# A change to a kernel

A Trainium2 kernel in raw Bass. Each change is traced through the code before it is run; then its result is given, and at the end why.

## The inputs

From the reference program:

~~~python
kernel_name = 'mk_perceiver_d1_seqx_r2_cd80c0'
~~~

The reference program's inputs, by name, type and shape:

~~~text
x: float32 [2, 128, 1024]
ctx_1024: float32 [2, 2048, 512]
mask_BxS2_bf1: bool [2, 2048]
L0_xattn_Wq: float32 [1024, 2048]
L0_xattn_Wk: float32 [512, 1024]
L0_xattn_Wv: float32 [512, 1024]
L0_xattn_Wo: float32 [2048, 1024]
L0_attn_mask: int32 [2, 1, 1024]
L0_attn_in_proj_w: float32 [8512, 1024]
L0_attn_conv_w: float32 [4352, 1, 4]
L0_attn_conv_b: float32 [4352]
L0_attn_A_log: float32 [64]
L0_attn_dt_bias: float32 [64]
L0_attn_D: float32 [64]
L0_attn_norm_w: float32 [4096]
L0_attn_out_proj_w: float32 [1024, 4096]
L0_ffn_gate_w: float32 [16, 1024]
L0_ffn_w1: float32 [16, 1408, 1024]
L0_ffn_w2: float32 [16, 1024, 704]
L0_ffn_shared_w1: float32 [2816, 1024]
L0_ffn_shared_w2: float32 [1024, 1408]
~~~

## The kernel

This version passes the check below. Parts that the changes do not touch are left out, as marked.

~~~python
from contextlib import ExitStack
import concourse.bass as bass
from concourse import mybir
ALU = mybir.AluOpType
ACT = mybir.ActivationFunctionType
AX = mybir.AxisListType
F32 = mybir.dt.float32
F32R = mybir.dt.float32r
U8 = mybir.dt.uint8
P = 128
BATCH, SEQ, DM = 2, 128, 1024
KD = DM // P
TOK = BATCH * SEQ
# ... lines 14 to 29 left out
HALF = 512
QUADS = (0, 2, 1, 3)
class Chain:
    def __init__(self, eng, sem, base=0):
        self.eng, self.sem, self.base, self.n = eng, sem, base, 0
# ... lines 35 to 47 left out
        mm = pe.matmul(out, sl, mh, start=False, stop=last and i == n - 1)
    return mm
def by_quad(row):
    return row.rearrange("p (a k h) -> p a k h", a=4, k=KD)
def blocks_by_quad(row):
    return row.rearrange("p (k a h) -> p a k h", a=4, k=KD)
def layernorm_block(nc, sems, round_, t, load_ahead, used_up=()):
    chain, var_ready, std_ready, xn_ready, turned, hi_written, lo_written = sems
    two, four = 2 * round_, 4 * round_
    with nc.Block() as block:
# ... lines 58 to 65 left out
        def _(dve):
# ... lines 67 to 77 left out
            for b in range(BATCH):
                for g in range(2):
                    n = 2 * b + g
                    dve.wait_ge(hi_written, four + n + 1)
                    bank = t.bank[n][:, :].rearrange("p (k s) -> p k s", k=4)
                    at = (slice(None), slice(4 * g, 4 * g + 4), slice(b * SEQ, (b + 1) * SEQ))
                    dve.tensor_tensor(t.xn_lo[at], bank, t.xn_hi[at].bitcast(F32),
                                      ALU.subtract).then_inc(lo_written, 1)
        @block.scalar
        def _(act):
# ... lines 88 to 91 left out
            for b in range(BATCH):
                for g in range(2):
                    n = 2 * b + g
                    act.wait_ge(turned, four + n + 1)
                    bank = t.bank[n][:, :].rearrange("p (k s) -> p k s", k=4)
                    act.activation(t.xn_hi[:, 4 * g:4 * g + 4, b * SEQ:(b + 1) * SEQ], bank,
                                   ACT.Copy).then_inc(hi_written, 1)
        @block.tensor
        def _(pe):
            for b in range(BATCH):
                pe.wait_ge(xn_ready, two + b + 1)
                for g in range(2):
                    for k in range(4):
                        at = (4 * g + k) * P
                        mm = pe.transpose(t.bank[2 * b + g][:, k * P:(k + 1) * P],
                                          t.xn[:, b, at:at + P], t.ident[:, :])
                    mm.then_inc(turned, 1)
def attention_block(nc, sem, x, ctx_in, mask, Wq, Wk, Wv, Wo, t, a):
# ... lines 110 to 132 left out
        sem(n) for n in ("scores_filled", "scores_read", "max_done", "negmax_ready", "exp_done"))
# ... lines 134 to 137 left out
    OUT = [t.bank[0], t.bank[1]]
    PVB = t.bank[2]
    A = [t.bank[3], t.bank[4], t.bank[5]]
    J = [t.bank[6], t.bank[7]]
# ... lines 142 to 150 left out
    def wq_split(u, hi):
        n = u % 3
        if n == 2:
            return (a.w_hi if hi else a.w_lo)[:, :]
        return (a.v_hi if hi else a.v_lo)[:, 4 * n:4 * n + 4, :].rearrange("p i d -> p (i d)")
    def wo_split(u, hi):
        if u == 2 * HEADS - 1:
            return (a.wv_hi if hi else a.wv_lo)[:, :, :, :].rearrange("p k j d -> p (k j d)")
        return (a.w_hi if hi else a.w_lo)[:, :]
    def values(i, n, hi):
        if i < SB // 2:
            return (a.v_hi if hi else a.v_lo)[:, i:i + n, :]
        return (t.xn_hi if hi else t.xn_lo)[:, i - SB // 2:i - SB // 2 + n, :]
# ... lines 164 to 167 left out
    with nc.Block() as block:
        @block.sync
        def _(sp):
# ... lines 171 to 181 left out
            def load_wq(u):
# ... lines 183 to 187 left out
                sp.dma_start(wq_rows(u).rearrange("p (k n) -> p k n", k=KD), src).then_inc(wq_loaded[u % 4], 16)
# ... lines 189 to 284 left out
        def _(act):
# ... lines 286 to 368 left out
            for n in range(4):
                act.wait_ge(ln_turned, n + 1)
                b, g = n // 2, n % 2
                act.activation(t.xn_hi[:, 4 * g:4 * g + 4, b * SEQ:(b + 1) * SEQ],
# ... lines 373 to 431 left out
        def _(dve):
            c_mask, c_ln = Chain(dve, chain), Chain(dve, ln_chain)
            def ready_mask(b):
# ... lines 435 to 437 left out
                c_mask.link(dve.tensor_reduce(a.any_valid[:, b:b + 1], a.mask_bias[:, :], AX.X, ALU.max))
                c_mask.link(dve.tensor_scalar(a.mask_bias[:, :], a.mask_bias[:, :], 1.0, -MASKED,
                                              ALU.subtract, ALU.mult))
            def lo_ctx(b, i):
                dve.wait_ge(ctx_hi, SB * b + i + 1)
                at = (slice(None), slice(None), slice(i * P, (i + 1) * P))
# ... lines 444 to 455 left out
            def lo_k(h, chunks=range(CH)):
                for c in chunks:
                    dve.wait_ge(k_hi, CH * h + c + 1)
                    at = slice(c * HALF, (c + 1) * HALF)
# ... lines 460 to 468 left out
            def scores(h, ot_of=None):
                for j in range(2):
                    for ch in range(CH):
                        u = j * CH + ch
                        dve.wait_ge(scores_filled, 2 * CH * h + u + 1)
                        at = slice(ch * HALF, (ch + 1) * HALF)
                        dve.tensor_tensor_reduce(out=a.p[:, j, at], in0=A[u % 3][:, :], in1=a.mask_bias[:, at],
                                                 scale=1.0, scalar=LOWEST, op0=ALU.add, op1=ALU.max,
# ... lines 477 to 480 left out
                    dve.tensor_reduce(a.rowmax[:, j:j + 1], a.chunkmax[:, j * CH:(j + 1) * CH], AX.X,
# ... lines 482 to 506 left out
            def add_out(b):
                dve.wait_ge(out_filled, 2 * KVH * (b + 1))
                for n in range(2):
                    at = slice(n * HALF, (n + 1) * HALF)
                    dve.tensor_tensor(t.x_res[:, b, at], OUT[n][:, :], t.x_res[:, b, at], ALU.add).then_inc(out_read, 1)
# ... lines 512 to 524 left out
            def ln_low():
                for n in range(4):
                    dve.wait_ge(ln_hi, n + 1)
                    b, g = n // 2, n % 2
                    at = (slice(None), slice(4 * g, 4 * g + 4), slice(b * SEQ, (b + 1) * SEQ))
                    dve.tensor_tensor(t.xn_lo[at], LNB[n][:, :].rearrange("p (k s) -> p k s", k=4),
                                      t.xn_hi[at].bitcast(F32), ALU.subtract).then_inc(ln_lo, 1)
# ... lines 532 to 599 left out
        def _(pe):
# ... lines 601 to 612 left out
            def project_k(h, chunks=range(CH)):
                pe.wait_ge(wk_lo, h + 1)
                for c in chunks:
# ... lines 616 to 627 left out
                    at = slice(c * HALF, (c + 1) * HALF)
# ... lines 629 to 631 left out
            def project_q(u):
# ... lines 633 to 638 left out
                ks = [slice(k * HD, (k + 1) * HD) for k in range(KD)]
                split3(pe, J[u % 2][:, 0:TOK], [((wh[:, ks[k]], wl[:, ks[k]]), (t.xn_hi[:, k, :], t.xn_lo[:, k, :]))
                                                for k in range(KD)], True, True).then_inc(q_filled, 1)
            def project_v(p, f):
# ... lines 643 to 653 left out
                for q in range(2):
                    at = slice((2 * f + q) * P, (2 * f + q + 1) * P)
# ... lines 656 to 660 left out
            def scores(h, between=None):
                pe.wait_ge(k_lo, CH * h + CH)
                pe.wait_ge(q_lo, h + 1)
                for j in range(2):
                    for c in range(CH):
# ... lines 666 to 671 left out
                        at = slice(c * HALF, (c + 1) * HALF)
# ... lines 673 to 698 left out
            def weigh_values(h, between=None, turning=False):
# ... lines 700 to 707 left out
                ds = slice(h % 2 * HD, (h % 2 + 1) * HD)
                for r in range(GR):
# ... lines 710 to 713 left out
                    for q in range(2):
                        i, at = 2 * r + q, slice(q * 2 * SEQ, (q + 1) * 2 * SEQ)
# ... lines 716 to 723 left out
            def project_out(h, j):
# ... lines 725 to 729 left out
                at = slice(j * SEQ, (j + 1) * SEQ)
                for n in range(2):
                    ws = slice(n * HALF, (n + 1) * HALF)
# ... lines 733 to 761 left out
                        turn_ctx(1, i)
                        if i == 8:
                            project_out(first, 1)
                    weigh_values(second, between=lambda: [turn_ctx(1, i) for i in range(SB - 2, SB)])
                    project_k(after)
                elif after < HEADS:
                    project_k(after, range(2))
                    project_out(first, 1)
                    project_k(after, (2,))
                    weigh_values(second, between=lambda: project_k(after, (3,)))
                else:
                    weigh_values(second, between=lambda: project_out(first, 1))
                if after < HEADS:
                    for f in range(FILLS):
                        project_v(p + 1, f)
                        if f == 1:
                            project_out(second, 0)
                        if f == 4:
                            project_out(second, 1)
                else:
                    project_out(second, 0)
                    project_out(second, 1)
def project(pe, t, f, out, w, s):
# ... lines 785 to 790 stand in the diff
        for h in range(2):
            at = slice(h * HALF, (h + 1) * HALF)
            mm = split3(pe, t.bank[2 * b + h][:, :],
                        [((hi[:, rows], lo[:, rows]), (f.w_hi[:, s, 2, at], f.w_lo[:, s, 2, at]))], first, last)
    return mm
def load_head_tiles(sp, m, in_proj):
    r0 = 2 * INTER
    for w, (r, n) in enumerate(((r0, P), (r0 + P, P), (r0 + 2 * P, SSM_H))):
        sp.dma_start(m.head_rows[0:n, w, :], in_proj[r:r + n, :]).then_inc(m.head_tiles[w], 16)
def load_mixer_vectors(sp, m, conv_w, conv_b, A_log, dt_bias, D, norm_w):
    done = m.vectors_loaded
    sp.dma_start(m.vec_rows[:, 2 * P:6 * P], conv_w.rearrange("(i p) o k -> i (p o k)", p=P)).then_inc(done, 16)
    sp.dma_start(m.vec_rows[:, P:2 * P], conv_b.rearrange("(i p) -> i p", p=P)).then_inc(done, 16)
    sp.dma_start(m.vec_rows[0:XB, 0:P], norm_w.rearrange("(i p) -> i p", p=P)).then_inc(done, 16)
    sp.dma_start(m.dtb[:, :], bc(dt_bias.rearrange("(a h) -> a h", a=1), 0, P)).then_inc(done, 16)
    sp.dma_start(m.alog[:, :], bc(A_log.rearrange("(a h) -> a h", a=1), 0, P)).then_inc(done, 16)
    sp.dma_start(m.drow[:, :], bc(D.rearrange("(a h) -> a h", a=1), 0, P)).then_inc(done, 16)
def mixer_load_rows(sp, m, in_proj, i, w, s):
    for a in QUADS:
        src = in_proj[bass.ds(i * P + (0 if w else INTER), P), a * 2 * P:(a + 1) * 2 * P]
        sp.dma_start(m.nat[a * Q:(a + 1) * Q, s, w, :].rearrange("p (b h) -> p b h", b=4),
                     src.rearrange("(b o) h -> o b h", o=Q)).then_inc(m.rows_loaded[w][s], 16)
def mixer_head_block(nc, sem, in_proj, t, m):
    nat, wh, wl = m.head_nat, m.w_hi, m.w_lo
# ... lines 815 to 822 left out
    with nc.Block() as block:
# ... lines 824 to 835 left out
        def _(act):
# ... lines 837 to 839 left out
            for q in range(5):
                act.wait_ge(turned, q + 1)
                w, half = q // 2, q % 2
                act.activation(wh[:, 0, w, half * HALF:(half + 1) * HALF], t.bank[q][:, :],
                               ACT.Copy).then_inc(hi_w, 1)
            act.wait_ge(padded, 1)
            for n in range(2):
# ... lines 847 to 849 left out
                act.activation(m.xpad[:, :, 3:3 + SEQ], t.bank[5 + n][:, 0:TOK].rearrange("p (b s) -> p b s", b=BATCH),
# ... lines 851 to 864 left out
        def _(dve):
            c = Chain(dve, chain)
            dve.wait_ge(vectors_turned, 1)
            columns = t.bank[6][:, 0:XB + 5 * (XB + 2)]
# ... lines 869 to 871 left out
            for j in range(2):
                half = slice(j * HP, (j + 1) * HP)
# ... lines 874 to 876 left out
            for q in range(5):
                dve.wait_ge(hi_w, q + 1)
                w, half = q // 2, q % 2
                at = (slice(None), 0, w, slice(half * HALF, (half + 1) * HALF))
                dve.tensor_tensor(wl[at], t.bank[q][:, :], wh[at].bitcast(F32), ALU.subtract).then_inc(lo_w, 1)
            dve.wait_ge(projected, 3)
            dve.tensor_copy(m.dtT[:, :], t.bank[7][0:SSM_H, 0:TOK]).then_inc(dtT_ready, 1)
            for n in range(2):
# ... lines 885 to 890 left out
                dve.scalar_tensor_tensor(m.bc[:, n, :], m.th[:, :], 1.0, m.z[:, :], ALU.add,
                                         ALU.mult).then_inc(bc_ready, 1)
            dve.wait_ge(projected, 4)
            c.link(dve.tensor_tensor(m.zdt[:, :, :], t.bank[1][:, 0:2 * SSM_H].rearrange("p (b h) -> p b h", b=BATCH),
                                     bc(m.dtb[:, :].rearrange("p (a h) -> p a h", a=1), 1, BATCH), ALU.add))
            dve.scalar_tensor_tensor(m.nabs[:, :, :], m.zdt[:, :, :], -1.0, m.zdt[:, :, :], ALU.mult, ALU.min).then_inc(zdt_ready, 1)
            dve.wait_ge(exp_dt, 1)
            dve.tensor_scalar(m.w_dt[:, :, :], m.e_dt[:, :, :], 1.0, None, ALU.add).then_inc(w_ready, 1)
# ... lines 899 to 901 left out
            c.link(dve.tensor_tensor(m.d_dt[:, :, :], m.d_dt[:, :, :], m.is0[:, :, :], ALU.add))
# ... lines 903 to 907 left out
            c.link(dve.tensor_tensor(m.d_dt[:, :, :], m.d_dt[:, :, :], m.is0[:, :, :], ALU.add))
            c.link(dve.scalar_tensor_tensor(m.zdt[:, :, :], m.zdt[:, :, :], 0.0, m.d_dt[:, :, :], ALU.max, ALU.add))
# ... lines 910 to 917 left out
            c.link(dve.scalar_tensor_tensor(m.gm[:, :, :], t.bank[0][:, 0:TOK].rearrange("p (b s) -> p b s", b=BATCH),
# ... lines 919 to 921 left out
        def _(pe):
            pe.wait_ge(m.vectors_loaded, 16 * 6)
            pe.transpose(t.bank[6][:, 0:XB], m.vec_rows[0:XB, 0:P], t.ident[0:XB, 0:XB])
            for k in range(5):
                at = XB + k * (XB + 2)
                rows = m.vec_rows[:, P:2 * P] if k == 0 else m.vec_rows[:, 2 * P:].rearrange("i (p k) -> i k p", k=4)[:, k - 1, :]
                mm = pe.transpose(t.bank[6][:, at:at + XB + 2], rows, t.ident[0:XB + 2, 0:XB + 2])
            mm.then_inc(vectors_turned, 1)
            for w in range(3):
                n = SSM_H if w == 2 else P
                pe.wait_ge(arranged, w + 1)
                for half in range(1 if w == 2 else 2):
                    blocks = KD if w == 2 else 4
                    for r in range(blocks):
                        k = 4 * half + r
                        mm = pe.transpose(t.bank[2 * w + half][:, r * n:(r + 1) * n],
# ... lines 938 to 940 left out
            for w in range(2):
                pe.wait_ge(lo_w, 2 * w + 2)
                ks = [slice(k * P, (k + 1) * P) for k in range(KD)]
                split3(pe, t.bank[5 + w][:, 0:TOK], [((wh[:, 0, w, ks[k]], wl[:, 0, w, ks[k]]),
                                                       (t.xn_hi[:, k, :], t.xn_lo[:, k, :])) for k in range(KD)],
                       True, True).then_inc(projected, 1)
            pe.wait_ge(lo_w, 5)
            hs = [slice(k * SSM_H, (k + 1) * SSM_H) for k in range(KD)]
            split3(pe, t.bank[7][0:SSM_H, 0:TOK],
                   [((wh[:, 0, 2, hs[k]], wl[:, 0, 2, hs[k]]), (t.xn_hi[:, k, :], t.xn_lo[:, k, :]))
                    for k in range(KD)], True, True).then_inc(projected, 1)
            pe.wait_ge(dtT_ready, 1)
            for b in range(BATCH):
                mm = pe.transpose(t.bank[1][:, b * SSM_H:(b + 1) * SSM_H], m.dtT[:, b * SEQ:(b + 1) * SEQ],
# ... lines 955 to 957 left out
            for b in range(BATCH):
                at = slice(b * SEQ, (b + 1) * SEQ)
                mm = pe.matmul(t.bank[0][:, at], m.bc[:, 0, at], m.bc[:, 1, at], start=True, stop=True)
            mm.then_inc(g_filled, 1)
CONV_LINKS = 3 * BATCH
def conv(dve, chain, base, t, m, i, done):
    def col(k):
        return m.convw[:, bass.ds(i, 1), k:k + 1].rearrange("p a k -> p (a k)")
    for k in range(4):
        for b in range(BATCH):
            z, x = m.z[:, b * SEQ:(b + 1) * SEQ], m.xpad[:, b, k:k + SEQ]
            if k:
                dve.wait_ge(chain, base + (BATCH * (k - 1) + b + 1))
                ins = dve.scalar_tensor_tensor(z, x, col(k), z, ALU.mult, ALU.add)
            else:
                ins = dve.tensor_scalar(z, x, col(0), m.convb[:, bass.ds(i, 1)], ALU.mult, ALU.add)
# ... lines 974 to 976 left out
def mixer_block(nc, sem, in_proj, out_proj, t, m, f, gate_w, sw1, sw2):
    SBK, YBK, XBK, GBK = t.bank[4], t.bank[5], t.bank[6], t.bank[7]
    TANH_X, YV, YG = XBK[:, TOK:2 * TOK], YBK[:, TOK:2 * TOK], GBK[:, TOK:2 * TOK]
# ... lines 980 to 987 left out
    gate_filled, tanh_g, sg_ready, y_filled, y_ready, yg_ready, squared, sq_added = (
        sem("mix_" + n) for n in ("gate", "tanhg", "sg", "y", "yready", "yg", "squared", "sqadded"))
# ... lines 990 to 994 left out
    with nc.Block() as block:
        @block.sync
        def _(sp):
# ... lines 998 to 1005 left out
            def load_cols(i):
                if i < STEPS:
# ... lines 1008 to 1010 left out
                    sp.dma_start(m.nat_c[:, i % 2, :].rearrange("p (h i) -> p h i", h=KD), src).then_inc(cols_loaded[i % 2], 16)
# ... lines 1012 to 1027 left out
        def _(pool):
# ... lines 1029 to 1034 left out
            def split_gate(i):
                pool.wait_ge(hi_gate, i + 1)
                pool.tensor_tensor(m.w_lo[:, i % 2, 1, :], m.wt[:, 1, :], m.w_hi[:, i % 2, 1, :].bitcast(F32),
# ... lines 1038 to 1044 left out
            def add_squares(i):
# ... lines 1046 to 1048 left out
                pool.tensor_tensor(m.sumsq[:, :], m.sumsq[:, :], m.sq[:, :], ALU.add).then_inc(sq_added, 1)
# ... lines 1050 to 1061 left out
        def _(act):
            def high_x(i):
# ... lines 1064 to 1066 left out
                act.activation(m.w_hi[:, i % 2, 0, :], m.wt[:, 0, :], ACT.Copy).then_inc(hi_x, 1)
            def high_gate(i):
                act.wait_ge(turned_gate, i + 1)
                if i >= 2:
                    act.wait_ge(gate_filled, i - 1)
                act.activation(m.w_hi[:, i % 2, 1, :], m.wt[:, 1, :], ACT.Copy).then_inc(hi_gate, 1)
            def high_cols(i, half):
                act.wait_ge(cols_turned, 2 * i + half + 1)
                act.activation(m.w_hi[:, i % 2, 2, half * HALF:(half + 1) * HALF], SBK[:, :], ACT.Copy).then_inc(hi_cols, 1)
# ... lines 1076 to 1082 left out
            def step(i):
# ... lines 1084 to 1087 left out
                else:
                    act.wait_ge(f.up_turned, 1)
                    act.wait_ge(gate_filled, STEPS - 1)
# ... lines 1091 to 1093 left out
                elif i + 2 == STEPS:
                    act.wait_ge(f.gate_turned, 1)
# ... lines 1096 to 1102 left out
                act.wait_ge(gate_filled, i + 1)
                act.activation(m.thg[:, :], GBK[:, 0:TOK], ACT.Tanh, scale=0.5).then_inc(tanh_g, 1)
# ... lines 1105 to 1119 left out
            act.wait_ge(f.gate_turned, 2)
# ... lines 1121 to 1125 left out
            act.wait_ge(gate_filled, STEPS)
            high(act, f, At(1), 1).then_inc(f.up_hi, 1)
        @block.vector
        def _(dve):
            def turn_x(i):
# ... lines 1131 to 1133 left out
                dve.transpose(m.wt[:, 0, :].rearrange("p (k b o) -> p b k o", k=KD, b=4),
                              m.nat[:, i % 2, 0, :].rearrange("p (b k h) -> p b k h", b=4, k=KD)).then_inc(turned_x, 1)
            def turn_gate(i):
# ... lines 1137 to 1139 left out
                dve.transpose(m.wt[:, 1, :].rearrange("p (k b o) -> p b k o", k=KD, b=4),
                              m.nat[:, i % 2, 1, :].rearrange("p (b k h) -> p b k h", b=4, k=KD)).then_inc(turned_gate, 1)
            def split_x(i):
                dve.wait_ge(hi_x, i + 1)
                dve.tensor_tensor(m.w_lo[:, i % 2, 0, :], m.wt[:, 0, :], m.w_hi[:, i % 2, 0, :].bitcast(F32),
                                  ALU.subtract).then_inc(lo_x, 1)
            def split_cols(i, half):
                at = (slice(None), i % 2, 2, slice(half * HALF, (half + 1) * HALF))
                dve.wait_ge(hi_cols, 2 * i + half + 1)
                dve.tensor_tensor(m.w_lo[at], SBK[:, :], m.w_hi[at].bitcast(F32), ALU.subtract).then_inc(lo_cols, 1)
            def convolve(i):
                dve.wait_ge(tapped, i + 1)
                for late in range(1, 4):
# ... lines 1153 to 1155 left out
                    dve.scalar_tensor_tensor(z, by_batch(XBK[:, 0:TOK])[:, :, 0:SEQ - late], m.convw[:, i, 3 - late:4 - late], z,
                                             ALU.mult, ALU.add).then_inc(conved, 1)
            def make_x(i):
                dve.wait_ge(tanh_x, i + 1)
                dve.scalar_tensor_tensor(m.xs[:, i % 2, :], TANH_X, 1.0, m.z[:, :], ALU.add, ALU.mult).then_inc(xs_ready, 1)
            def step(i):
                dve.wait_ge(xt_filled, i + 1)
                for j in range(2):
                    at = slice(j * HP, (j + 1) * HP)
# ... lines 1165 to 1174 left out
                elif i + 2 == STEPS:
                    dve.wait_ge(f.rows_loaded[0], 64)
                    turn_row_tile(dve, f, At(0), 0).then_inc(f.gate_turned, 1)
# ... lines 1178 to 1184 left out
                elif i + 2 == STEPS:
                    dve.wait_ge(f.gate_hi, 1)
                    low(dve, f, At(0), 0).then_inc(f.gate_lo, 1)
                else:
                    dve.wait_ge(f.rows_loaded[1], 64)
                    dve.wait_ge(lo_x, STEPS)
                    turn_row_tile(dve, f, At(1), 0).then_inc(f.gate_turned, 1)
                dve.wait_ge(tanh_g, i + 1)
                dve.scalar_tensor_tensor(m.sg[:, :], m.thg[:, :], 1.0, GBK[:, 0:TOK], ALU.add, ALU.mult).then_inc(sg_ready, 1)
                dve.wait_ge(y_filled, i + 1)
                dve.scalar_tensor_tensor(YV, m.xs[:, i % 2, :], m.dcol[:, i:i + 1], YBK[:, 0:TOK], ALU.mult,
                                         ALU.add).then_inc(y_ready, 1)
# ... lines 1197 to 1217 left out
            low(dve, f, At(1), 0).then_inc(f.gate_lo, 1)
# ... lines 1219 to 1221 left out
        def _(pe):
            def project_x(i):
# ... lines 1224 to 1226 left out
                project(pe, t, m, XBK[:, 0:TOK], 0, i % 2).then_inc(x_filled, 1)
            def project_gate(i):
# ... lines 1229 to 1231 left out
                project(pe, t, m, GBK[:, 0:TOK], 1, i % 2).then_inc(gate_filled, 1)
# ... lines 1233 to 1293 left out
class At:
    def __init__(self, phase, r=None):
        self.phase, self.r = phase, r
        self.par, self.slot = phase % 2, phase % NAT
        self.j, self.chunk = phase % JB, phase % JB // 4
    def times(self, per_step, plus):
        base = per_step * self.phase + plus
        return base if self.r is None else self.r * (per_step * GROUP * JB) + base
    def after(self, n):
        return At(self.phase + n, self.r)
# ... lines 1304 to 1322 left out
def has(at, ahead):
    return at.r is not None or 0 <= at.phase + ahead < STEPS
# ... lines 1325 to 1345 left out
def turn_row_tile(dve, f, at, w):
    to = f.wt[:, at.par, w, :].rearrange("p (k b o) -> p b k o", k=KD, b=4)
    for e in range(2):
        n = 4 * w + 2 * e if at.shared() else 4 * e + 2 * w
        ins = dve.transpose(to[:, 2 * e:2 * e + 2], f.nat[:, at.slot, n:n + 2, :].rearrange("p c (k h) -> p c k h", k=KD))
    return ins
def turn_col_tile(dve, f, at):
    jj = at.j % 4
    return dve.transpose(f.wt[:, at.par, 2, :].rearrange("p (b h) -> p b h", h=Q), f.cols[at.chunk][:, :, jj * Q:(jj + 1) * Q])
def high(act, f, at, w):
    return act.activation(f.w_hi[:, at.par, w, :], f.wt[:, at.par, w, :], ACT.Copy)
def low(eng, f, at, w):
    return eng.tensor_tensor(f.w_lo[:, at.par, w, :], f.wt[:, at.par, w, :], f.w_hi[:, at.par, w, :].bitcast(F32), ALU.subtract)
def ffn_block(nc, sem, w1, w2, sw1, sw2, out, t, f, r):
    gate_turned, up_turned, cols_turned = f.gate_turned, f.up_turned, sem("ffn_cols_turned")
    gate_hi, up_hi, cols_hi = f.gate_hi, f.up_hi, sem("ffn_cols_hi")
    gate_lo, up_lo, cols_lo = f.gate_lo, f.up_lo, sem("ffn_cols_lo")
    x_added, chain, var_ready, std_ready, xn_ready, turned, xn_hi, xn_lo = (
        sem("fln_" + x) for x in ("added", "chain", "var", "std", "xn", "turned", "hi", "lo"))
    gw_turned, gw_copied, gw_ready, made, logits_filled, logit_read, max_ready, exp_done = (
        sem("rt_" + x) for x in ("gwturned", "gwcopied", "gw", "made", "logits", "logit", "max", "exp"))
    comb_ready, comb_turned, combT_hi, combT_lo, spread, spread_read = (
        sem("rt_" + x) for x in ("comb", "cturned", "cThi", "cTlo", "spread", "sread"))
# ... lines 1369 to 1374 stand in the diff
    LEAD = 2
    def silu_of(at):
        return GBK[at.par][:, TOK:2 * TOK]
    def act_of(at):
        return UBK[at.par][:, TOK:2 * TOK]
    with nc.Block() as block:
        @block.sync
        def _(sp):
            def body(at):
                new = at.after(NAT)
                if at.r is None and at.phase < 0 or not has(at, NAT):
                    return
                sp.wait_ge(up_turned, at.times(1, 1))
                if new.shared():
                    ffn_load_shared_rows(sp, f, sw1, new.j)
                else:
                    ffn_load_rows(sp, f, new.slot, w1, new.pair() - 1, new.j)
                if new.j % 4 == 0:
                    if new.shared():
                        sp.wait_ge(turned, 4)
                        sp.wait_ge(made, ALL_MADE)
                        ffn_load_shared_cols(sp, f, new.chunk, sw2)
                    else:
                        sp.wait_ge(cols_turned, at.times(1, -3))
# ... lines 1399 to 1405 left out
        def _(pool):
            def lo(at, w, hi_done, lo_done):
                pool.wait_ge(hi_done, at.times(1, 1))
                low(pool, f, at, w).then_inc(lo_done, 1)
            def body(at):
                if has(at, 2):
                    lo(at.after(2), 1, up_hi, up_lo)
                if has(at, 1):
                    lo(at.after(1), 2, cols_hi, cols_lo)
            lo(At(1), 1, up_hi, up_lo)
            pool.wait_ge(gw_copied, 2)
            pool.tensor_tensor(r.gw[:, :, 1, :], r.gwt[:, :, :], r.gw[:, :, 0, :].bitcast(F32), ALU.subtract).then_inc(gw_ready, 1)
            pool.memset(r.comb[:, 0:1, :], 1.0).then_inc(made, 1)
            pool.memset(r.sel_f[:, :, :], 0.0).then_inc(made, 1)
            pool.memset(r.ltri[:, :, :], 1.0).then_inc(made, 1)
            pool.wait_ge(made, 3)
            pool.affine_select(out=r.ltri[:, :, :], in_=r.ltri[:, :, :], compare_op=ALU.is_gt, fill=0.0, base=0,
                               pattern=[[1, EXPERTS], [-1, EXPERTS]], channel_multiplier=0).then_inc(made, 1)
            for half in range(2):
                view = r.sel_f[:, :, half * HP:(half + 1) * HP]
                pool.affine_select(out=view, in_=view, compare_op=ALU.not_equal, fill=1.0, base=-half,
                                   pattern=[[-2, PAIRS], [0, HP]], channel_multiplier=1).then_inc(made, 1)
            pool.wait_ge(made, 6)
            pool.tensor_copy(r.sel[:, :, :], r.sel_f[:, :, :]).then_inc(made, 2)
            lo(At(0), 2, cols_hi, cols_lo)
            over_steps(pool, LEAD, body, 0)
        @block.scalar
        def _(act):
            def hi(at, w, turned, hi_done, used):
                act.wait_ge(turned, at.times(1, 1))
                if has(at, -2):
# ... lines 1437 to 1446 stand in the diff
                    act.wait_ge(summed, at.times(1, -1))
                act.activation(f.a_hi[:, at.par, :], act_of(at), ACT.Copy).then_inc(act_hi, 1)
            def body(at):
                if has(at, 2):
                    hi(at.after(2), 0, gate_turned, gate_hi, gate_filled)
                if has(at, 0):
                    act_high(at)
                if at.r is None and at.phase == 1:
                    weigh_experts()
                if at.r is None and at.phase == TURN_AT + 1:
                    act.wait_ge(comb_turned, 1)
                    act.activation(r.combT_hi[:, :], GBK[TURN_AT % 2][0:EXPERTS, 0:TOK], ACT.Copy).then_inc(combT_hi, 1)
                if at.r is None and 0 <= at.phase - SPREAD_AT - 1 < 2:
                    keep_spread(at.phase - SPREAD_AT - 1)
                if has(at, 2):
                    hi(at.after(2), 1, up_turned, up_hi, up_filled)
                if has(at, 1):
                    silu(at.after(1))
                    hi(at.after(1), 2, cols_turned, cols_hi, summed)
            def weigh_experts():
                act.wait_ge(max_ready, 1)
                for b in range(BATCH):
                    act.activation(r.prob[:, b, :], r.logit[:, b, :], ACT.Exp, bias=r.negmax[:, b:b + 1],
                                   accum_out=r.psum[:, b:b + 1]).then_inc(exp_done, 1)
            def keep_spread(n):
                for v, bank in enumerate((GBK[(SPREAD_AT + n) % 2], UBK[(SPREAD_AT + n) % 2])):
                    act.wait_ge(spread, 2 * n + v + 1)
                    first = 4 * n + 2 * v + 1
                    act.activation(r.comb[:, first:first + 2, :], bank[:, :].rearrange("p (a s) -> p a s", a=2),
                                   ACT.Copy).then_inc(spread_read, 1)
            def high_xn(b, g):
                act.wait_ge(turned, 2 * b + g + 1)
                bank = t.bank[2 * b + g][:, :].rearrange("p (k s) -> p k s", k=4)
                act.activation(t.xn_hi[:, 4 * g:4 * g + 4, b * SEQ:(b + 1) * SEQ], bank, ACT.Copy).then_inc(xn_hi, 1)
# ... lines 1481 to 1484 left out
            gw_bank = GBK[0][:, 0:KD * EXPERTS].rearrange("p (k e) -> p k e", k=KD)
            act.activation(r.gw[:, :, 0, :], gw_bank, ACT.Copy).then_inc(gw_copied, 1)
            act.activation(r.gwt[:, :, :], gw_bank, ACT.Copy).then_inc(gw_copied, 1)
            deviation(0)
            high_xn(0, 0)
            deviation(1)
            high_xn(0, 1)
            high_xn(1, 0)
            high_xn(1, 1)
            silu(At(0))
            hi(At(0), 2, cols_turned, cols_hi, summed)
            over_steps(act, LEAD, body, 0)
        @block.vector
        def _(dve):
            def turn_rows(at, w, split, done):
                if has(at, -2):
                    dve.wait_ge(split, at.times(1, -1))
                dve.wait_ge(f.rows_loaded[at.slot], at.rows_landed())
                turn_row_tile(dve, f, at, w).then_inc(done, 1)
            def turn_cols(at):
                if has(at, -2):
                    dve.wait_ge(cols_lo, at.times(1, -1))
                dve.wait_ge(f.cols_loaded[at.chunk], at.cols_landed())
                turn_col_tile(dve, f, at).then_inc(cols_turned, 1)
# ... lines 1509 to 1522 stand in the diff
                dve.tensor_tensor(f.a_lo[:, at.par, :], act_of(at), f.a_hi[:, at.par, :].bitcast(F32),
# ... lines 1524 to 1534 stand in the diff
                if has(at, 2):
                    gate_low(at.after(2))
                if has(at, 0):
                    act_low(at)
                if at.r is None and at.phase == 0:
                    read_logits()
                if at.r is None and at.phase in (1, 3):
                    compare(at.phase // 2)
                if at.r is None and at.phase in (2, 4):
                    choose(at.phase // 2 - 1)
                if at.r is None and at.phase == TURN_AT + 1:
                    dve.wait_ge(combT_hi, 1)
                    dve.tensor_tensor(r.combT_lo[:, :], GBK[TURN_AT % 2][0:EXPERTS, 0:TOK], r.combT_hi[:, :].bitcast(F32),
                                      ALU.subtract).then_inc(combT_lo, 1)
                if at.r is None and at.phase == SHARED_STEPS - LEAD - 1:
                    dve.wait_ge(spread_read, 4)
            def read_logits():
                dve.wait_ge(logits_filled, 1)
                parts = t.bank[0][:, 0:BATCH * 2 * EXPERTS].rearrange("p (b v e) -> p b e v", b=BATCH, v=2)
                ins = dve.tensor_reduce(r.logit[:, :, :], parts, AX.X, ALU.add)
                ins.then_inc(logit_read, 1)
                dve.wait_ge(logit_read, 1)
                c.link(dve.tensor_reduce(r.negmax[:, :], r.logit[:, :, :], AX.X, ALU.max))
# ... lines 1558 to 1568 left out
            def choose(b):
# ... lines 1570 to 1572 left out
                c.link(dve.tensor_tensor(r.gt[:, :, :], r.gt[:, :, :], r.eq[:, :, :], ALU.add))
                c.link(dve.tensor_reduce(r.rank[:, :], r.gt[:, :, :], AX.X, ALU.add))
                dve.scalar_tensor_tensor(r.weight[:, b, :], r.rank[:, :], TOPK - 0.5, r.prob[:, b, :], ALU.is_lt,
                                         ALU.mult).then_inc(comb_ready, 1)
            def add_mixed(b):
                for h in range(2):
                    at = slice(h * HALF, (h + 1) * HALF)
                    ins = dve.scalar_tensor_tensor(t.x_res[:, b, at], t.bank[2 * b + h][:, :], t.mix_rstd[:, b:b + 1],
                                                   t.x_res[:, b, at], ALU.mult, ALU.add)
# ... lines 1582 to 1595 left out
            moments(0)
            add_mixed(1)
            normalise(0)
            moments(1)
            normalise(1)
            for b in range(BATCH):
                for g in range(2):
                    dve.wait_ge(xn_hi, 2 * b + g + 1)
                    bank = t.bank[2 * b + g][:, :].rearrange("p (k s) -> p k s", k=4)
                    at = (slice(None), slice(4 * g, 4 * g + 4), slice(b * SEQ, (b + 1) * SEQ))
                    dve.tensor_tensor(t.xn_lo[at], bank, t.xn_hi[at].bitcast(F32), ALU.subtract).then_inc(xn_lo, 1)
            turn_cols(At(0))
            dve.wait_ge(made, 1)
            over_steps(dve, LEAD, body, 0)
            dve.wait_ge(summed, STEPS)
            for b in range(BATCH):
                for h in range(2):
                    at = slice(h * HALF, (h + 1) * HALF)
                    dve.tensor_tensor(t.x_res[:, b, at], t.bank[2 * b + h][:, :], t.x_res[:, b, at],
                                      ALU.add).then_inc(y_ready, 1)
        @block.tensor
        def _(pe):
# ... lines 1618 to 1636 stand in the diff
                accumulate(pe, t, f, f.a_hi[:, at.par, :], f.a_lo[:, at.par, :], at.par,
                           at.r is None and at.phase == 0, at.phase == STEPS - 1).then_inc(summed, 1)
            def body(at):
                if has(at, 1):
                    gate(at.after(1))
                    up(at.after(1))
                if at.r is None and at.phase == TURN_AT:
                    turn_weights()
                if at.r is None and 0 <= at.phase - SPREAD_AT < 2:
                    spread_weights(at.phase - SPREAD_AT)
                if has(at, 0):
                    if at.r is None and at.phase == 0:
                        pe.wait_ge(logit_read, 1)
                    add_up(at)
            def choose_logits():
                pe.wait_ge(gw_ready, 1)
                for b in range(BATCH):
                    out = t.bank[0][:, b * 2 * EXPERTS:(b + 1) * 2 * EXPERTS]
                    for k in range(KD):
                        both = r.gw[:, k, :, :].rearrange("p v e -> p (v e)")
                        pe.matmul(out, t.xn_hi[:, k, b * SEQ:(b + 1) * SEQ], both, start=k == 0, stop=False)
                        mm = pe.matmul(out, t.xn_lo[:, k, b * SEQ:(b + 1) * SEQ], both, start=False, stop=k == KD - 1)
                mm.then_inc(logits_filled, 1)
            def turn_weights():
                pe.wait_ge(comb_ready, 2)
                pe.wait_ge(weighted, TURN_AT + 1)
                for b in range(BATCH):
                    mm = pe.transpose(GBK[TURN_AT % 2][0:EXPERTS, b * SEQ:(b + 1) * SEQ], r.weight[:, b, :], t.ident[:, :])
                mm.then_inc(comb_turned, 1)
            def spread_weights(n):
                pe.wait_ge(combT_lo, 1)
                pe.wait_ge(made, ALL_MADE)
                pe.wait_ge(weighted, SPREAD_AT + n + 1)
                pe.wait_ge(act_lo, SPREAD_AT + n + 1)
                for v, bank in enumerate((GBK[(SPREAD_AT + n) % 2], UBK[(SPREAD_AT + n) % 2])):
                    for h in range(2):
                        out, which = bank[:, h * TOK:(h + 1) * TOK], r.sel[:, 4 * n + 2 * v + h, :]
                        pe.matmul(out, which, r.combT_hi[:, :], start=True, stop=False)
                        mm = pe.matmul(out, which, r.combT_lo[:, :], start=False, stop=True)
                    mm.then_inc(spread, 1)
            pe.wait_ge(f.gw_loaded, 64)
            for k in range(KD):
                mm = pe.transpose(GBK[0][:, k * EXPERTS:(k + 1) * EXPERTS], f.gw[:, k * P:(k + 1) * P], t.ident[0:EXPERTS, 0:EXPERTS])
            mm.then_inc(gw_turned, 1)
            for b in range(BATCH):
                pe.wait_ge(xn_ready, b + 1)
                for g in range(2):
                    for k in range(4):
                        at = (4 * g + k) * P
                        mm = pe.transpose(t.bank[2 * b + g][:, k * P:(k + 1) * P], r.xn[:, b, at:at + P], t.ident[:, :])
                    mm.then_inc(turned, 1)
            pe.wait_ge(gw_copied, 2)
            pe.wait_ge(xn_lo, 4)
            gate(At(0))
            up(At(0))
            choose_logits()
            over_steps(pe, LEAD, body, 0)
class Tensors:
    pass
def program(nc, x, ctx_1024, mask, Wq, Wk, Wv, Wo, in_proj_w, conv_w, conv_b, A_log, dt_bias, D, norm_w,
            out_proj_w, gate_w, w1, w2, shared_w1, shared_w2, out):
    with ExitStack() as whole:
        def sem(name):
            return whole.enter_context(nc.semaphore(name))
        def maker(stack, prefix):
            def sb(name, shape, dt=F32):
                return stack.enter_context(nc.sbuf_tensor(prefix + name, shape, dt))
            return sb
# ... lines 1705 to 1712 stand in the diff
        t.after = sb("after", [P, P], F32R)
        t.eps = sb("eps", [P, 1])
        t.stats = sb("stats", [P, BATCH, 2, 6])
        t.meanvar = sb("meanvar", [P, BATCH, 2])
        t.std = sb("std", [P, BATCH])
        t.rstd = sb("rstd", [P, BATCH])
        t.mix_rstd = sb("mix_rstd", [P, BATCH])
        t.apart = sb("apart", [P, 56])
        t.bank = [whole.enter_context(nc.psum_tensor(f"bank{n}", [P, HALF], F32)) for n in range(8)]
        made = sem("masks_made")
        with nc.sbuf_tensor("after_f", [P, P], F32) as after_f, nc.Block() as block:
            @block.gpsimd
            def _(pool):
                pool.memset(t.ident[:, :], 0.0).then_inc(made, 1)
                pool.memset(t.ones[:, :], 1.0).then_inc(made, 1)
                pool.memset(t.tri[:, :], 1.0).then_inc(made, 1)
                pool.memset(after_f[:, :], 1.0).then_inc(made, 1)
                pool.wait_ge(made, 4)
                pool.affine_select(out=t.ident[:, :], in_=t.ident[:, :], compare_op=ALU.not_equal, fill=1.0, base=0,
                                   pattern=[[-1, P]], channel_multiplier=1)
                pool.affine_select(out=t.tri[:, :], in_=t.tri[:, :], compare_op=ALU.is_ge, fill=0.0, base=0,
                                   pattern=[[1, P]], channel_multiplier=-1)
# ... lines 1735 to 1740 left out
        with ExitStack() as stack:
# ... lines 1742 to 1758 left out
            a.w_hi = sb("w_hi", [P, DM], F32R)
            a.w_lo = sb("w_lo", [P, DM], F32R)
# ... lines 1761 to 1764 left out
            a.v_hi = sb("v_hi", [P, KD, 2 * HD], F32R)
            a.v_lo = sb("v_lo", [P, KD, 2 * HD], F32R)
# ... lines 1767 to 1781 left out
        sb = maker(whole, "f_")
        f.nat = sb("nat", [P, NAT, 8, 2 * P])
        f.cols = [sb("cols0", [P, DM // Q, 4 * Q])]
        f.w_hi = sb("w_hi", [P, 2, 3, DM], F32R)
        f.w_lo = sb("w_lo", [P, 2, 3, DM], F32R)
# ... lines 1787 to 1791 left out
        f.gate_turned, f.up_turned, f.gate_hi, f.up_hi, f.gate_lo, f.up_lo = (
            sem("ffn_" + x) for x in ("gate_turned", "up_turned", "gate_hi", "up_hi", "gate_lo", "up_lo"))
        with ExitStack() as stack:
# ... lines 1795 to 1803 left out
            m.wt, m.w_hi, m.w_lo = f.wt[:, 1, 0:2, :], f.w_hi, f.w_lo
# ... lines 1805 to 1831 left out
            m.sumsq = sb("sumsq", [P, TOK])
            m.dtT = sb("dtT", [SSM_H, TOK])
            m.bc = sb("bc", [P, 2, TOK])
            m.gm = sb("gm", [P, BATCH, SEQ])
            m.xdt = sb("xdt", [P, BATCH, 2, P])
            m.atri_hi = sb("atri_hi", [P, HALF], F32R)
            m.atri_lo = sb("atri_lo", [P, HALF], F32R)
            m.e = sb("e", [P, HALF])
            m.mt = sb("mt", [P, HALF])
            m.apart = sb("apart", [P, 8])
            m.yn_hi = sb("yn_hi", [P, 2, TOK], F32R)
            m.yn_lo = sb("yn_lo", [P, 2, TOK], F32R)
            m.var = sb("var", [P, BATCH])
            m.std = sb("std", [P, BATCH])
            m.head_tiles = [sem(f"head_tile{w}") for w in range(3)]
            m.rows_loaded = [[sem(f"mix_rows{w}_{s}") for s in range(2)] for w in range(2)]
            def load_ahead(sp):
                load_head_tiles(sp, m, in_proj_w)
                load_mixer_vectors(sp, m, conv_w, conv_b, A_log, dt_bias, D, norm_w)
            layernorm_block(nc, ln_sems, 0, t, load_ahead, attention_sems)
            mixer_head_block(nc, sem, in_proj_w, t, m)
            mixer_block(nc, sem, in_proj_w, out_proj_w, t, m, f, gate_w, shared_w1, shared_w2)
        with ExitStack() as stack:
# ... lines 1855 to 1860 stand in the diff
            sb = maker(stack, "r_")
            r.comb = sb("comb", [P, PAIRS + 1, TOK])
            r.gwt = sb("gwt", [P, KD, EXPERTS])
            r.gw = sb("gw", [P, KD, 2, EXPERTS], F32R)
            r.logit = sb("logit", [P, BATCH, EXPERTS])
            r.prob = sb("prob", [P, BATCH, EXPERTS])
            r.weight = sb("weight", [P, BATCH, EXPERTS])
            r.negmax = sb("negmax", [P, BATCH])
            r.psum = sb("psum", [P, BATCH])
            r.ltri = sb("ltri", [P, EXPERTS, EXPERTS])
            r.eq = sb("eq", [P, EXPERTS, EXPERTS])
            r.gt = sb("gt", [P, EXPERTS, EXPERTS])
            r.rank = sb("rank", [P, EXPERTS])
            r.sel = sb("sel", [EXPERTS, PAIRS, P], F32R)
            r.combT_hi = sb("combT_hi", [EXPERTS, TOK], F32R)
            r.combT_lo = sb("combT_lo", [EXPERTS, TOK], F32R)
            lent = f.cols[1][:, :, :].rearrange("p b i -> p (b i)")
            r.xn = lent[:, 0:BATCH * DM].rearrange("p (b d) -> p b d", b=BATCH)
            r.sel_f = lent[0:EXPERTS, 2 * DM:3 * DM].rearrange("e (q p) -> e q p", q=PAIRS)
            ffn_block(nc, sem, w1, w2, shared_w1, shared_w2, out, t, f, r)
_INS = ["x", "ctx_1024", "mask_BxS2_bf1", "L0_xattn_Wq", "L0_xattn_Wk", "L0_xattn_Wv", "L0_xattn_Wo",
        "L0_attn_in_proj_w", "L0_attn_conv_w", "L0_attn_conv_b", "L0_attn_A_log", "L0_attn_dt_bias", "L0_attn_D",
        "L0_attn_norm_w", "L0_attn_out_proj_w", "L0_ffn_gate_w", "L0_ffn_w1", "L0_ffn_w2", "L0_ffn_shared_w1",
# ... lines 1884 to 1900 left out
~~~

## The check

Each version is built for the chip and then run in the instruction-level simulator with its race detector on. The run must end, and the outputs must be finite and agree with the reference within bounds. A version can fail by a data race, a semaphore race, a deadlock, NaN or inf, wrong values, a read of memory that it has not written, or a refusal by the build. The simulator fills memory that was never written with NaN and refuses most reads of bytes that still belong to an earlier tile.

## Change 1, to the kernel above

~~~diff
--- before.py
+++ after.py
@@ -785,6 +785,12 @@
     ks = [slice(k * P, (k + 1) * P) for k in range(KD)]
     return split3(pe, out, [((f.w_hi[:, s, w, ks[k]], f.w_lo[:, s, w, ks[k]]),
                              (t.xn_hi[:, k, :], t.xn_lo[:, k, :])) for k in range(KD)], True, True)
+def project_wide(pe, t, f, bank, w, s):
+    for k in range(KD):
+        at = slice(k * P, (k + 1) * P)
+        pe.matmul(bank[:, :], f.w_hi[:, s, w, at], t.xn_both[:, k, :, :].rearrange("p v s -> p (v s)"), start=k == 0, stop=False)
+        mm = pe.matmul(bank[:, 0:TOK], f.w_lo[:, s, w, at], t.xn_hi[:, k, :], start=False, stop=k == KD - 1)
+    return mm
 def accumulate(pe, t, f, hi, lo, s, first, last):
     for b in range(BATCH):
         rows = slice(b * SEQ, (b + 1) * SEQ)
@@ -1369,6 +1375,7 @@
     ALL_MADE = 8
     TURN_AT, SPREAD_AT = 5, 6
     gate_filled, silu_done, weighted, up_filled = (sem("ffn_" + x) for x in ("gate", "silu", "weighted", "up"))
+    gate_added, up_added = sem("ffn_gate_added"), sem("ffn_up_added")
     act_ready, act_hi, act_lo, summed, y_ready, stored = (
         sem("ffn_" + x) for x in ("act", "acthi", "actlo", "summed", "y", "stored"))
     GBK, UBK = (t.bank[4], t.bank[5]), (t.bank[6], t.bank[7])
@@ -1437,10 +1444,8 @@
                     act.wait_ge(used, at.times(1, -1))
                 high(act, f, at, w).then_inc(hi_done, 1)
             def silu(at):
-                act.wait_ge(gate_filled, at.times(1, 1))
-                if has(at, -2):
-                    act.wait_ge(weighted, at.times(1, -1))
-                act.activation(silu_of(at), GBK[at.par][:, 0:TOK], ACT.Silu).then_inc(silu_done, 1)
+                act.wait_ge(gate_added, at.times(1, 1))
+                act.activation(silu_of(at), f.gate[:, at.par, :], ACT.Silu).then_inc(silu_done, 1)
             def act_high(at):
                 act.wait_ge(act_ready, at.times(1, 1))
                 if has(at, -2):
@@ -1509,14 +1514,17 @@
             def gate_low(at):
                 dve.wait_ge(gate_hi, at.times(1, 1))
                 low(dve, f, at, 0).then_inc(gate_lo, 1)
+            def add_halves(at, to, bank, filled, added):
+                dve.wait_ge(filled, at.times(1, 1))
+                dve.tensor_reduce(to, bank[:, :].rearrange("p (v s) -> p s v", v=2), AX.X, ALU.add).then_inc(added, 1)
             def weigh(at):
                 dve.wait_ge(silu_done, at.times(1, 1))
                 share = r.comb[:, bass.ds(at.pair(), 1), :].rearrange("p a s -> p (a s)")
                 dve.tensor_tensor(f.sgc[:, at.par, :], silu_of(at), share, ALU.mult).then_inc(weighted, 1)
             def activate(at):
-                dve.wait_ge(up_filled, at.times(1, 1))
+                dve.wait_ge(up_added, at.times(1, 1))
                 dve.wait_ge(weighted, at.times(1, 1))
-                dve.tensor_tensor(act_of(at), UBK[at.par][:, 0:TOK], f.sgc[:, at.par, :],
+                dve.tensor_tensor(act_of(at), GBK[at.par][:, 0:TOK], f.sgc[:, at.par, :],
                                   ALU.mult).then_inc(act_ready, 1)
             def act_low(at):
                 dve.wait_ge(act_hi, at.times(1, 1))
@@ -1524,11 +1532,15 @@
                                   ALU.subtract).then_inc(act_lo, 1)
             def body(at):
                 if has(at, 0):
+                    add_halves(at, f.gate[:, at.par, :], GBK[at.par], gate_filled, gate_added)
+                if has(at, 2):
+                    turn_rows(at.after(2), 0, gate_lo, gate_turned)
+                if has(at, 0):
                     weigh(at)
                 if has(at, 2):
-                    turn_rows(at.after(2), 0, gate_lo, gate_turned)
                     turn_rows(at.after(2), 1, up_lo, up_turned)
                 if has(at, 0):
+                    add_halves(at, GBK[at.par][:, 0:TOK], UBK[at.par], up_filled, up_added)
                     activate(at)
                 if has(at, 1):
                     turn_cols(at.after(1))
@@ -1618,19 +1630,19 @@
             def gate(at):
                 pe.wait_ge(gate_lo, at.times(1, 1))
                 if has(at, -2):
-                    pe.wait_ge(silu_done, at.times(1, -1))
+                    pe.wait_ge(act_ready, at.times(1, -1))
                 if at.r is None and at.phase == TURN_AT + 2:
                     pe.wait_ge(combT_lo, 1)
                 if at.r is None and 0 <= at.phase - SPREAD_AT - 2 < 2:
                     pe.wait_ge(spread_read, 2 * (at.phase - SPREAD_AT - 2) + 1)
-                project(pe, t, f, GBK[at.par][:, 0:TOK], 0, at.par).then_inc(gate_filled, 1)
+                project_wide(pe, t, f, GBK[at.par], 0, at.par).then_inc(gate_filled, 1)
             def up(at):
                 pe.wait_ge(up_lo, at.times(1, 1))
                 if has(at, -2):
                     pe.wait_ge(act_lo, at.times(1, -1))
                 if at.r is None and 0 <= at.phase - SPREAD_AT - 2 < 2:
                     pe.wait_ge(spread_read, 2 * (at.phase - SPREAD_AT - 2) + 2)
-                project(pe, t, f, UBK[at.par][:, 0:TOK], 1, at.par).then_inc(up_filled, 1)
+                project_wide(pe, t, f, UBK[at.par], 1, at.par).then_inc(up_filled, 1)
             def add_up(at):
                 pe.wait_ge(cols_lo, at.times(1, 1))
                 pe.wait_ge(act_lo, at.times(1, 1))
@@ -1705,8 +1717,8 @@
         t = Tensors()
         sb = maker(whole, "t_")
         t.x_res = sb("x_res", [P, BATCH, DM])
-        t.xn_hi = sb("xn_hi", [P, KD, TOK], F32R)
-        t.xn_lo = sb("xn_lo", [P, KD, TOK], F32R)
+        t.xn_both = sb("xn_both", [P, KD, 2, TOK], F32R)
+        t.xn_hi, t.xn_lo = t.xn_both[:, :, 0, :], t.xn_both[:, :, 1, :]
         t.ident = sb("ident", [P, P])
         t.ones = sb("ones", [P, P])
         t.tri = sb("tri", [P, P])
@@ -1855,6 +1867,7 @@
             sb = maker(stack, "f_")
             f.cols += [sb(f"cols{c}", [P, DM // Q, 4 * Q]) for c in (1, 2)]
             f.sgc = sb("sgc", [P, 2, TOK])
+            f.gate = sb("gate", [P, 2, TOK])
             f.a_hi = sb("a_hi", [P, 2, TOK], F32R)
             f.a_lo = sb("a_lo", [P, 2, TOK], F32R)
             r = Tensors()
~~~

### Trace

**Step 1, the hunks in order.**
- `project_wide` is new: it fills all 512 columns of a bank, with w_hi times (xn_hi | xn_lo) in both halves and w_lo times xn_hi added to columns 0:256.
- Semaphores `gate_added` and `up_added` are new.
- `silu` waits on `gate_added`, reads `f.gate`, and drops its `weighted` wait. It still writes `GBK[par][:, 256:512]`.
- `add_halves` is new on Vector. `activate` waits on `up_added` and reads `GBK[par][:, 0:TOK]` in place of UBK.
- The Vector `body` reduces the gate bank first and moves one `turn_rows` earlier. Before `activate` it reduces UBK into `GBK[par][:, 0:TOK]`.
- `gate` replaces its `silu_done` wait by `act_ready`. `gate` and `up` call `project_wide`.
- `t.xn_both` [P, 8, 2, 256] replaces two tensors, and the old names become views of it.
- `f.gate` [P, 2, 256] is added, 2048 bytes per partition.

**Step 2, arithmetic and legality of `project_wide`.** For k=0 the first matmul has `start=True` over 512 fp32 columns, which is exactly one 2 KiB bank. The w_lo matmul then adds to columns 0:256 without a start. Through k=7 the left half holds hi·hi + lo·hi, and the right half holds hi·xn_lo. Their sum is the old three-term product. The moving operand is `t.xn_both[:, k, :, :]`, contiguous, 512 elements. The final matmul, which carries the stop, writes only the left half; the Trainium skill's PSUM page says the last flag has no observable effect on hardware, so the sum is unaffected.

**Step 3, the views.** `t.xn_hi[:, k, :]` is 256 contiguous elements at k·512. The printed writers use `[:, 4g:4g+4, b*SEQ:...]`, which needs only separate strides. `values` in attention returns a slice over several blocks; its callers are left out, so whether they flatten it cannot be read here. SBUF for xn is unchanged in total, 16384 bytes per partition. The only growth is the 2 KiB of `f.gate`; the total cannot be formed.

**Step 4, new operands.** `tensor_reduce` gets `p s v` with v=2 from one bank and writes [P, 256] fp32. Its output is `f.gate` in SBUF or GBK in PSUM, both four-byte. `activate` has one PSUM input (GBK) and one SBUF input (`f.sgc`), so the limit of one PSUM tensor input is kept. `f.gate[par]` is written by `add_halves` before `gate_added`, and `silu` waits for that, so no unwritten read occurs.

**Step 5, rewriting `f.gate` two steps later.** Could `add_halves(2)` overwrite slot 0 while `silu(0)` reads it? Vector ran `weigh(0)` earlier, behind `silu_done >= 1`. That wait closes it.

**Step 6, bank reuse on the ordinary path.** Phase 0: gate fills bank 4; reduce, `gate_added`=1; silu writes bank 4 right; `silu_done`=1; weigh, `weighted`=1; the UBK reduce writes bank 4 left, `up_added`=1; activate reads it and writes bank 6 right, `act_ready`=1. Phase 2's `gate` waits `act_ready >= 1`, covering the weigh, the left-half write and its read. Phase 2's `up` waits `act_lo >= 1`, covering `act_high` and `act_low` on bank 6. A middle trip, phase 7, needs `act_ready >= 6` and `act_lo >= 6`, the completions of phase 5. The last phase waits on STEPS-2 in the same manner. The write of GBK left follows the gate reduce through `gate_added`, silu and `silu_done`, waited on in `weigh`.

**Step 7, is there a wait cycle?** ACT runs `silu(At(0))` before its loop and needs `gate_added >= 1` from Vector body 0. Vector reaches that after `xn_hi` 4, `turn_cols(At(0))` and `made >= 1`. The `xn_hi` increments precede silu on ACT, and Pool's memset follows `gw_copied`, also earlier on ACT. PE's `gate(At(0))` needs `xn_lo >= 4`, from before the Vector loop. Pool's first `lo(At(1), 1, ...)` needs `up_hi` 2, whose ACT lines precede the loop in the left-out part or stand earlier; the change leaves them alone. In body p, ACT blocks in `silu(p+1)` until Vector body p+1 starts. Body p on Vector needs `gate_hi(p+2)` and `act_hi(p)`, both issued before that silu. PE's `gate(p+1)` needs `act_ready(p-1)`, one Vector body back. No cycle is found.

**Step 8, the special users of GBK.** With `TURN_AT` = 5, `turn_weights` transposes into `GBK[1][0:EXPERTS, ...]`, columns 0:256 of bank 5. Its waits are:
`pe.wait_ge(comb_ready, 2)` and `pe.wait_ge(weighted, TURN_AT + 1)`, that is `weighted >= 6`.
Formerly bank 5's left half was dead once silu(5) had read it, and `weighted` 6 implied that. Is it still dead? Vector body 5 now does, in order: `weigh(5)`, raising `weighted` to 6; `turn_rows(At(7), 1, ...)`; `add_halves(at, GBK[at.par][:, 0:TOK], UBK[at.par], ...)`, writing bank 5 columns 0:256; then `activate(5)`, reading them.

So the PE wait is met before both new accesses. Do other PE waits cover them? PE body 5 first runs `gate(6)`, waiting `act_ready >= 5` (phase 4), and `up(6)`, waiting `act_lo >= 5` (phase 4). `comb_ready` 2 comes from `choose(1)`, Vector body 4. The wait `act_lo >= 6` stands in `add_up(5)`, after `turn_weights` in the PE stream. Conversely, Vector's `up_filled >= 6` was supplied by `up(5)` in PE body 4, so it does not order the transpose either, and `comb_turned` is consumed only by ACT. Nothing orders the two engines.

The overlap is partitions 0:EXPERTS, columns 0:256 of bank 5: PE write against Vector write, and PE write against Vector read. The PSUM page also treats simultaneous access by two engines to one bank and quadrant as a collision.

**Step 9, the remaining special steps.** `spread_weights(0)` waits `act_lo >= 7` and `spread_weights(1)` waits `act_lo >= 8`, both after the matching `activate`. `gate(7)` waits `combT_lo`, covering the ACT and Vector reads of the transposed weights. `gate(8)` and `up(8)` wait on `spread_read` 1 and 2. These stay ordered.

**Step 10, weighing.** The fault found is the missing order between `turn_weights` and the phase-5 up sum parked in bank 5. It exists on every schedule as an unordered pair. Corrupted routing weights would be a later consequence. The flattening of xn views in left-out lines remains unseen. The forecast is a data race on bank 5 at phase 5.

Verdict before the run: it fails with a data race (chance of passing: 5 in 100).

### Result

The version failed with a data race.

~~~text
PsumBankConflict: PSUM bank conflict (core 0): PE WRITE(bank5) and the earlier DVE READ(bank5) both use PSUM bank 5, partitions 0-31, and nothing orders them: the earlier instruction is DVE instruction #1413 and engine PE is only synchronized with DVE instructions through #1409.
Prior Instruction I-16819 : DVE TensorTensor wait:S[ffn_weighted]>=6 out=[dt.float32@bank7_set+256:[[512, 128], [1, 256]]] in=[dt.float32@bank5_set:[[512, 128], [1, 256]], dt.float32@f_sgc_set+256:[[512, 128], [1, 256]]] op=AluOpType.mult  update:S[ffn_act]++1
Current Instruction I-18554 :  PE Matmult wait:S[ffn_weighted]>=6 out=[dt.float32@bank5_set:[[512, 16], [1, 128]]] in=[dt.float32@t_ident_set:[[128, 128], [1, 128]], dt.float32@r_weight_set:[[32, 128], [1, 16]]] start_tensor_calc=True stop_tensor_calc=True is_transpose=True tile_size=(128, 32) tile_position=(0, 0) 
~~~

## Trying a fix

Step 8 found this. DVE #1409 is `weigh(5)`; two transposes and the up reduce lead to #1413, `activate(5)`, reading bank 5. The PE transpose waits only for `ffn_weighted` 6. `turn_weights` must wait for `act_ready` 6, which #1413 itself raises as `ffn_act`.

~~~diff
--- before.py
+++ after.py
@@ -1672,5 +1672,5 @@
             def turn_weights():
                 pe.wait_ge(comb_ready, 2)
-                pe.wait_ge(weighted, TURN_AT + 1)
+                pe.wait_ge(act_ready, TURN_AT + 1)
                 for b in range(BATCH):
                     mm = pe.transpose(GBK[TURN_AT % 2][0:EXPERTS, b * SEQ:(b + 1) * SEQ], r.weight[:, b, :], t.ident[:, :])
~~~

`act_ready` 6 follows the phase-5 reduce and its read, so both precede the transposes. It needs only `up(5)`, issued in PE body 4, and `add_up(5)` already needs the later `act_lo` 6, so no new cycle is seen. The spread steps wait for `act_lo`, and `gate(7)` for `combT_lo`. What remains is a hidden fault in the later phases or in left-out loop code. No storage is added. A pass is likely. Chance of passing: 90 in 100.

The patched version passed the check.

The pass confirms the order before the transposes; the patched version was not run on a chip. It cures the fault and keeps the whole change, giving up the overlap of the transposes with the phase-5 up reduce and multiply. "It needs only `up(5)`" is false: Vector first passes `silu_done` 6, `gate_lo` 6 and `up_lo` 6. "must wait" is too strong: `act_lo` 6 would also order it. No other place shows the slip.

## Why change 1 failed

The deciding rule is that two engines need an order per PSUM bank and quadrant, whatever the columns. It comes from the message and the Trainium skill's PSUM page, which reports `PSUM_COLLISION`, wrong reads and dropped writes on trn2, so a chip is exposed whenever the accesses overlap in time. Here the bytes overlap too: transposes that run before `activate(5)` has read the parked up sum can overwrite part of it, and the reduce can overwrite transposed weights.

Before the change `activate` read `UBK[at.par][:, 0:TOK]`, so Vector and ACT left bank 5 alone from `weigh(5)` until the transposes, and the wait for `weighted` 6 was enough. The change added the reduce and the read after that event and left the wait as it was.

The trace in hindsight. Step 8 decided it, by listing Vector body 5 in order and then checking other PE waits. Recounted, its numbers hold.

The patched version passes with everything else unchanged. That settles, for the check, the doubt in step 3 about left-out code flattening the xn views, the space total that could not be formed, and the point that step 7 left open, where ACT raises `up_hi` to 2 (the increment for `At(1)` is printed, at the end of the mixer's ACT code). It also supports the orders claimed in steps 5, 6 and 9.

To carry over. When a change stores a new value in a PSUM bank that was dead after an earlier event, list every use of that bank by another engine, reads and one-off uses at a single phase included. Check that each is ordered, directly or through other waits, before or after the new write and before or after each access of the new value by another engine; a wait for the old event no longer shows that it comes after them.
